# A change to a kernel

A Trainium2 kernel in raw Bass. Each change is traced through the code before it is run; then its result is given, and at the end why.

## The inputs

The reference program's inputs, by name, type and shape:

~~~text
x: float32 [16, 64, 256]
ctx_2048: float32 [16, 64, 256]
pos_BxS2: int32 [16, 64]
itok_BxS_4096_4607: int32 [16, 64]
mask_1xSxS2_ff0: float32 [1, 64, 64]
g_xattn: float32 [4]
g_ffn: float32 [4]
L0_xattn_Wi: float32 [768, 16]
L0_xattn_bi: float32 [16]
L0_xattn_Wf: float32 [768, 16]
L0_xattn_bf: float32 [16]
L0_xattn_ln_scale: float32 [256]
L0_ffn_w_gate: float32 [1024, 256]
L0_ffn_w_up: float32 [1024, 256]
L0_ffn_w_down: float32 [256, 1024]
L1_xattn_Wq: float32 [64, 64]
L1_xattn_bq: float32 [64]
L1_xattn_Wk: float32 [64, 64]
L1_xattn_bk: float32 [64]
L1_xattn_Wv: float32 [64, 64]
L1_xattn_bv: float32 [64]
L1_xattn_Wo: float32 [64, 64]
L1_xattn_bo: float32 [64]
L1_ffn_router_w: float32 [256, 8]
L1_ffn_gate_w: float32 [8, 256, 512]
L1_ffn_up_w: float32 [8, 256, 512]
L1_ffn_down_w: float32 [8, 512, 256]
L2_xattn_Wq: float32 [256, 2048]
L2_xattn_bq: float32 [2048]
L2_xattn_Wk: float32 [256, 512]
L2_xattn_bk: float32 [512]
L2_xattn_Wv: float32 [256, 512]
L2_xattn_bv: float32 [512]
L2_xattn_Wo: float32 [2048, 256]
L2_xattn_qn_w: float32 [128]
L2_xattn_kn_w: float32 [128]
L2_ffn_gate_w: float32 [16, 256]
L2_ffn_expert_up_w: float32 [16, 352, 256]
L2_ffn_expert_down_w: float32 [16, 256, 176]
L2_ffn_shared_up_w: float32 [704, 256]
L2_ffn_shared_down_w: float32 [256, 352]
L3_xattn_Wq: float32 [2048, 256]
L3_xattn_Wk: float32 [512, 256]
L3_xattn_Wv: float32 [512, 256]
L3_xattn_Wo: float32 [256, 2048]
L3_xattn_q_norm_w: float32 [128]
L3_xattn_k_norm_w: float32 [128]
L3_ffn_w_gate_up: float32 [2048, 256]
L3_ffn_w_proj: float32 [256, 1024]
~~~

## The kernel

This version passes the check below. Parts that the changes do not touch are left out, as marked.

~~~python
from contextlib import ExitStack
import numpy as np
import concourse.bass as bass
from concourse import mybir
F32 = mybir.dt.float32
BF16 = mybir.dt.bfloat16
I32 = mybir.dt.int32
ALU = mybir.AluOpType
ACT = mybir.ActivationFunctionType
AX = mybir.AxisListType
P = 128
B, S, D = 16, 64, 256
N = B * S
NT = N // P
KC = D // P
HALF = N // 2
LN_EPS = 1e-5
ROUND = 12582912.0
# ... lines 19 to 22 left out
        self.sem, self.n = sem, 0
# ... lines 24 to 29 left out
        self.nc, self.at, self.end = nc, start, end
    def __call__(self, name, shape, dt):
        size = int(np.prod(shape[1:])) * (2 if dt == BF16 else 4)
        self.at = (self.at + 63) // 64 * 64
# ... lines 34 to 37 left out
class Turn:
    def __init__(self, sem, start):
        self.sem, self.start = sem, start
    def at(self, n):
        return self.sem, self.start + n
# ... lines 43 to 47 left out
def program(nc, a):
    ctx = ExitStack()
    with ctx:
        def sb(name, shape, dt=F32):
            return ctx.enter_context(nc.sbuf_tensor(name, shape, dt))
        def sem(name):
            return ctx.enter_context(nc.semaphore(name))
        xt = sb("x_tok", [P, NT, D])
        yt = sb("y_tok", [P, NT, D])
# ... lines 57 to 62 left out
        identb = sb("ident_bf16", [P, P], BF16)
# ... lines 64 to 81 left out
        ps = ctx.enter_context(nc.psum_tensor("psum", [P, 8, 512], F32))
        psb = ps[:, :, :].bitcast(BF16)
        dve_step, act_step, pool_step = Chain(sem("dve_step")), Chain(sem("act_step")), Chain(sem("pool_step"))
# ... lines 85 to 88 left out
        l0_ln = Turn(sem("l0_ln_scales_ready"), 0)
        y_ready = sem("y_ready")
# ... lines 91 to 97 left out
        def done(eng, last=None):
# ... lines 99 to 102 left out
            eng.sem_inc(stage_done, 1)
# ... lines 104 to 122 left out
        def ln_tiles(e, first, last):
            own = slice(first, last)
# ... lines 125 to 132 left out
            for i in range(first, last):
                e.tensor_scalar(yt[:, i, :], xt[:, i, :], mv[:, i, 0:1], rstd[:, i:i + 1],
                                ALU.subtract, ALU.mult).then_inc(y_ready, 1)
        def ln_shift(e, first, last, ready):
            own = slice(first, last)
# ... lines 138 to 142 left out
            e.scalar_tensor_tensor(shift[:, own], mv[:, own, 0], -1.0, rstd[:, own], ALU.mult, ALU.mult).then_inc(ready.sem, 1)
        def ln_scales(e, first, last, ready):
            for i in range(first, last):
                ins = e.bn_stats(st6[:, i, :], xt[:, i, :])
            dve_step(e, ins)
            ln_shift(e, first, last, ready)
        def ln_normalised(e, first, last):
            for i in range(first, last):
                e.activation(yt[:, i, :], xt[:, i, :], ACT.Identity, scale=rstd[:, i:i + 1], bias=shift[:, i:i + 1]).then_inc(y_ready, 1)
        def ln_dve(e):
            ln_tiles(e, 0, NT)
        def turn_pe(e, turn, src, ln=0, bank=0):
            for b in range(4):
                cc, th = b % 2, b // 2
                for j in range(4):
                    if ln:
                        e.wait_ge(y_ready, NT * (ln - 1) + 4 * th + j + 1)
                    ins = e.transpose(ps[:, bank + b, j * P:(j + 1) * P], src[:, 4 * th + j, cc * P:(cc + 1) * P], identf[:, :])
                ins.then_inc(yT_ps, 1)
        def turn_pe_routed(e, src, ln, route):
            def turned(b, first, last):
                cc, th = b % 2, b // 2
                for j in range(first, last):
                    e.wait_ge(y_ready, NT * (ln - 1) + 4 * th + j + 1)
# ... lines 167 to 176 left out
        def turn_act(e, turn, hi, bank=0):
            for b in range(4):
                cc, th = b % 2, b // 2
                e.wait_ge(yT_ps, 4 * turn + b + 1)
                e.activation(hi[:, cc, th * HALF:(th + 1) * HALF], ps[:, bank + b, :], ACT.Copy).then_inc(yTh_ready, 1)
        def turn_dve(e, turn, hi, lo, bank=0):
            for b in range(4):
                cc, th = b % 2, b // 2
# ... lines 185 to 187 left out
            e.sem_inc(yTl_ready, 1)
# ... lines 189 to 191 left out
        def dense(e, bank, turns, src=None):
            for _ in range(turns):
                e.matmul(ps[:, bank, :], identf[:, :], ct[:, 0:2, :] if src is None else src, start=True, stop=True, skip_group_check=True)
# ... lines 195 to 204 left out
        def setup_pe(e):
            e.wait_ge(loaded, LOADED)
            turn_pe(e, 0, ct)
            e.sem_inc(stage_done, 1)
        def setup_act(e):
# ... lines 210 to 212 left out
            e.sem_inc(stage_done, 1)
        def setup_dve(e):
# ... lines 215 to 221 left out
            ln_shift(e, 0, NT, l0_ln)
            e.wait_ge(loaded, LOADED)
            dve_step(e, e.tensor_copy(identb[:, :], identf[:, :]))
            e.sem_inc(stage_done, 1)
        def setup_pool(e):
            e.sem_inc(stage_done, 1)
        A2_EARLY_V = 4
        A2_TOTALS = dict(weights_loaded=16, wo_loaded=16, tables_loaded=64, tokens_in_psum=8, tokens_ready=8,
                         q_in_psum=32, q_squared=32, q_read=0, q_ready=32, squares_in_psum=32, squares_read=8, q_rstd_ready=8,
                         k_in_psum=NT + A2_EARLY_V, k_squared=8, k_read=8, k_sums_ready=8, k_rstd_ready=8, k_normed=8, kT_in_psum=8, kT_ready=8,
                         v_in_psum=NT - A2_EARLY_V, v_ready=NT - A2_EARLY_V, scores_in_psum=16, scores_read=16, max_ready=16, exp_ready=16, sums_ready=16, probs_ready=16,
                         probsT_in_psum=16, probsT_ready=16, outT_in_psum=16, outT_ready=16, wo_in_psum=8, x_ready=8)
        attention_sems = {n: sem("attention_" + n) for n in A2_TOTALS}
        EARLY = dict(k_in_psum=4, k_squared=4, k_read=4, k_sums_ready=3, k_normed=6, kT_ready=1)
        NH0, DH0 = 16, 16
        L0_G, L0_T = 4, N // 4
        m = Map(nc, ARENA, END - 36 * 1024)
        wg = m("l0_gate_w", [P, 6, 64], F32)
        wgh = m("l0_gate_w_hi", [P, 6, 64], BF16)
        wgl = m("l0_gate_w_lo", [P, 6, 64], BF16)
        l0bi = m("l0_bias", [P, 2], F32)
        l0rows = m("l0_rows", [P, 2, L0_T], F32)
        l0hm = m("l0_head_masks", [P, 2], F32)
        l0k = m("l0_part_factors", [P, 3], F32)
# ... lines 246 to 257 stand in the diff
        PP = m("l0_rhs_parts", [96, N], BF16)
        RH = m("l0_rhs_blocks", [96, 16, N], BF16)
        va = m("l0_values_1", [P, NT, NH0, DH0 + 1], F32)
        Hs = m("l0_h", [P, NT, NH0, DH0 + 1], F32)
# ... lines 262 to 268 stand in the diff
        l0n = m("l0_norms", [P, L0_U, 2 * NH0], F32)
        l0mu = m("l0_means", [P, L0_U, 2 * NH0], F32)
# ... lines 271 to 275 left out
        l0_g = sem("logits_in_psum")
        l0_f = sem("gate_input_ready")
# ... lines 278 to 283 stand in the diff
        l0_s = sem("l0_scores_in_psum")
        l0_p = sem("l0_decay_ready")
        l0_c = sem("l0_c_ready")
        l0_h = sem("l0_h_in_psum")
        l0_hs = sem("l0_h_ready")
# ... lines 289 to 294 stand in the diff
        l0_rs = attention_sems["k_sums_ready"]
        def l0_sync(e):
            e.dma_start(wg[:, :, :], a["l0_gates"].rearrange("(k p) n -> p k n", p=P)).then_inc(l0_in, 16)
            e.dma_start(l0bi[:, :], a["l0_bias"]).then_inc(l0_in, 16)
            e.dma_start(l0rows[:, :, :], a["l0_rows"].unsqueeze(0).broadcast_to([P, 2, L0_T])).then_inc(l0_in, 16)
            e.dma_start(l0hm[:, :], a["l0_head_masks"]).then_inc(l0_in, 16)
            e.dma_start(l0k[:, :], a["l0_part_factors"]).then_inc(l0_in, 16)
            e.dma_start(l0dl[:, :], a["l0_delta"]).then_inc(l0_in, 16)
# ... lines 303 to 316 left out
        def l0_pe(e):
# ... lines 318 to 320 left out
            def gate_part(bank, cols, first, last, hi, lo):
                for kc in range(first, last):
                    for n, (wt, xx) in enumerate(((wgh, hi), (wgl, hi), (wgh, lo))):
                        for g in range(L0_G):
                            ins = e.matmul(ps[32 * g:32 * g + 32, bank, 0:L0_T], wt[:, kc, cols], xx[:, kc % KC, g * L0_T:(g + 1) * L0_T],
                                           start=(kc == KC and n == 0), stop=(kc == KC - 1 and n == 2), skip_group_check=True, tile_position=(0, 32 * g))
                return ins
            for bank, cols in ((0, slice(32, 64)), (1, slice(0, 32))):
# ... lines 329 to 333 left out
            for c in range(2):
                ins = e.transpose(ps[:, 4, c * P:(c + 1) * P], MLD[:, c * P:(c + 1) * P], identf[:, :])
            ins.then_inc(l0_m, 1)
            dense(e, 6, 6)
# ... lines 338 to 343 stand in the diff
                    e.matmul(ps[:, c, :], identb[:, :], l0cm[:, :], start=True, stop=False, skip_group_check=True)
                    for b2 in range(2):
                        b = 2 * i + b2
                        ins = e.matmul(ps[64 * b2:64 * b2 + 64, c, :], LH[:, 64 * b:64 * b + 64],
                                       RH[:, 8 * c:8 * c + 8, 64 * b:64 * b + 64],
                                       start=False, stop=True, skip_group_check=True)
                ins.then_inc(l0_arg, 1)
            def scores(i):
                if i:
                    e.wait_ge(l0_c, i)
                else:
                    e.wait_ge(l0_e, 1)
                    e.wait_ge(l0_qb, 4)
                    e.wait_ge(l0_ql, 4)
                for hh in range(2):
                    for n, (kk, q) in enumerate(((cTh, Qh), (cTl, Qh), (cTh, Ql))):
                        for g in range(4):
                            r = slice(32 * g, 32 * g + 32)
                            for b2 in range(2):
                                t = slice(64 * (2 * i + b2), 64 * (2 * i + b2) + 64)
                                ins = e.matmul(ps[64 * b2:64 * b2 + 64, 2 + g, hh * P:(hh + 1) * P], kk[r, hh, t], q[r, hh, :, t],
                                               start=(n == 0), stop=(n == 2), skip_group_check=True, tile_position=(32 * g, 64 * b2))
                ins.then_inc(l0_s, 1)
            def heads_out(i):
                if i == 0:
                    e.wait_ge(l0_va, 2)
                e.wait_ge(l0_c, i + 1)
                if i >= 2:
                    e.wait_ge(l0_hs, i - 1)
                for h in range(NH0):
# ... lines 374 to 380 stand in the diff
                    ins = e.matmul(ps[:, 7, 500:503], onesf[:, :], f0c[:, 0:3], start=True, stop=True, skip_group_check=True)
# ... lines 382 to 394 stand in the diff
            ln_normalised(e, 0, NT)
            turn_act(e, 1, yTh, 4)
            e.wait_ge(l0_in, L0_IN)
            def q_by_head(n):
                cc, h2 = n // 2, n % 2
                e.activation(Qh[:, cc, h2, :], yTh[:, cc, :], ACT.Copy, scale=l0hm[:, h2:h2 + 1]).then_inc(l0_qb, 1)
# ... lines 401 to 403 left out
            act_step(e, e.activation(T_[:, 0:1], l0bi[:, 1:2], ACT.Exp))
            e.wait_ge(l0_g, 1)
            act_step(e, e.activation(T_[:, :], ps[:, 0, 0:L0_T], ACT.Abs, bias=l0bi[:, 1:2]))
            e.sem_inc(l0_f, 1)
            act_step(e, e.activation(T_[:, :], T_[:, :], ACT.Exp, scale=-1.0))
            e.activation(T_[:, :], T_[:, :], ACT.Ln, bias=1.0).then_inc(l0_l, 1)
            q_by_head(2)
# ... lines 411 to 416 stand in the diff
                e.activation(f0q[:, n, :], f0w[:, n, :], ACT.Abs, accum_out=f0c[:, n:n + 1]).then_inc(f0_r, 1)
                if n == 2:
                    e.wait_ge(f0_r, 3)
                    e.sem_inc(f0_su, 1)
            def f0_scaled(n):
                e.wait_ge(f0_sc, 1)
                e.activation(f0w[:, n, :], f0w[:, n, :], ACT.Identity, scale=f0c[:, 6 + n:7 + n], bias=f0c[:, 10:11]).then_inc(f0_r, 1)
            def f0_ternary(n):
                e.wait_ge(f0_r, 4 + n)
                e.activation(f0q[:, n, :], f0w[:, n, :], ACT.Sign, bias=f0c[:, 11:12]).then_inc(f0_q, 1)
            def squares(u):
                e.wait_ge(l0_d, u + 1)
# ... lines 429 to 439 stand in the diff
                    f0_scaled(i - 4)
                if i >= 3 and i % 2:
# ... lines 442 to 447 stand in the diff
            finish(e, 2)
        def l0_dve(e):
            e.memset(f0c[:, 10:11], ROUND)
            dve_step(e, e.memset(f0c[:, 11:12], -ROUND))
# ... lines 452 to 456 left out
            for n in range(4):
                cc, h2 = n // 2, n % 2
                e.tensor_scalar(Ql[:, cc, h2, :], yTl[:, cc, :], l0hm[:, h2:h2 + 1], None, ALU.mult).then_inc(l0_ql, 1)
# ... lines 460 to 466 left out
            dve_step(e, e.tensor_tensor_scan(M_[:, :], l0rows[:, 1, :], A_[:, :], 0.0, ALU.add, ALU.max))
            dve_step(e, e.tensor_tensor(MLD[:, :], F_[:, :], M_[:, :], ALU.add))
            e.sem_inc(l0_md, 1)
            for src, dst in ((A_, AP_), (M_, MP_)):
                rest = src
                for part in range(3):
                    dve_step(e, e.tensor_copy(dst[:, part, :], rest[:, :]))
                    if part < 2:
                        dve_step(e, e.tensor_tensor(E_[:, :], rest[:, :], dst[:, part, :], ALU.subtract))
                        rest = E_
            def parts(g):
                own, t = slice(32 * g, 32 * g + 32), slice(g * L0_T, (g + 1) * L0_T)
# ... lines 479 to 495 stand in the diff
                    dve_step(e, e.tensor_scalar(f0c[:, 3:6], ps[:, 7, 500:503], 1.0 / (FF0 * D), 1e-5, ALU.mult, ALU.max))
                    dve_step(e, e.reciprocal(f0c[:, 6:9], f0c[:, 3:6]))
                    e.sem_inc(f0_sc, 1)
                e.tensor_copy(Hs[:, i, :, :], ps[:, 6 + i % 2, 0:272].rearrange("p (h d) -> p h d", h=NH0)).then_inc(l0_hs, 1)
            by_head = "p (t h) -> p t h"
            def centred(u):
                two = slice(2 * u, 2 * u + 2)
                nn, mu = (t[:, u, :].rearrange(by_head, t=2) for t in (l0n, l0mu))
                hv, den = Hs[:, two, :, 0:DH0], Hs[:, two, :, DH0]
# ... lines 505 to 514 left out
            def variances(u):
# ... lines 516 to 521 left out
                e.sem_inc(l0_vr, 1)
            def residual(u):
                two = slice(2 * u, 2 * u + 2)
# ... lines 525 to 537 left out
            for i in range(NT):
# ... lines 539 to 541 left out
                if i % 2 == 0 and i // 2 + 1 < L0_G:
                    parts(i // 2 + 1)
                if i >= 2 and i % 2 == 0:
                    centred(i // 2 - 1)
                if i >= 3 and i % 2:
# ... lines 547 to 552 stand in the diff
            variances(L0_U - 1)
            residual(L0_U - 1)
            finish(e, 2)
# ... lines 556 to 568 left out
        f0x = m("f0_x_int", [P, NT, D], BF16)
        f0xT = m("f0_xT_int", [P, KC, N], BF16)
# ... lines 571 to 578 left out
        f0k = m("f0_token_factors", [P, 3, NT], F32)
        f0hd = sb("f0_hadamard", [P, P])
        f0c = sb("f0_scalars", [P, 32])
        f0m = sb("f0_absmax", [P, 4 * NT])
        f0_in = sem("f0_loaded")
        f0_q = sem("f0_weights_ready")
# ... lines 585 to 587 left out
        f0_r = attention_sems["k_normed"]
        f0_k = attention_sems["kT_ready"]
        f0_x = sem("tokens_encoded")
        f0_xp = sem("tokensT_in_psum")
        f0_xT = sem("tokensT_ready")
# ... lines 593 to 603 left out
        f0_zt = sem("interT_ready")
        f0_o = sem("down_in_psum")
        f0_ou = sem("f0_x_ready")
# ... lines 607 to 627 stand in the diff
                                       start=(kc == 0), stop=(kc == KC - 1))
                ins.then_inc(f0_gu, 1)
            def inter_turned(i):
                e.wait_ge(f0_bf, i + 1)
                if i:
# ... lines 633 to 638 stand in the diff
            def hadamard(i):
                e.wait_ge(f0_te, i + 1)
                if i:
# ... lines 642 to 645 left out
            def z_turned(i):
                e.wait_ge(f0_z, i + 1)
                e.wait_ge(f0_te, min(i + 2, NT))
                for j in range(FJ):
                    ins = e.transpose(psb[:, 6, j * P:(j + 1) * P], f0zq[:, i % 2, j * P:(j + 1) * P], identb[:, :])
                ins.then_inc(f0_ztp, 1)
            def down(i):
                if i == 0:
                    e.wait_ge(f0_q, 3)
# ... lines 655 to 658 left out
                for j in range(FJ):
                    ins = e.matmul(ps[:, 0, 0:D], f0zT[:, i % 2, j, :], f0q[:, 2, j * D:(j + 1) * D], start=(j == 0), stop=(j == FJ - 1))
                ins.then_inc(f0_o, 1)
# ... lines 662 to 667 stand in the diff
                if f0_tile(n, 0) is not None:
                    inter_turned(n)
                if f0_tile(n, 2) is not None:
                    down(n - 2)
                if f0_tile(n, 0) is not None:
                    hadamard(n)
# ... lines 674 to 686 stand in the diff
            def interT(i):
                e.wait_ge(f0_tp, i + 1)
                if i >= 2:
                    e.wait_ge(f0_zp, i - 1)
                e.activation(f0T[:, i % 2, :, :].rearrange("p j t -> p (j t)"), ps[:, 6:8, :].rearrange("p a b -> p (a b)"), ACT.Copy).then_inc(f0_te, 1)
            def rounded(i):
# ... lines 693 to 695 left out
                e.activation(f0z32[:, i % 2, :], ps[:, 4:6, :].rearrange("p a b -> p (a b)"), ACT.Identity,
                             scale=f0m[:, 24 + i:25 + i], bias=f0c[:, 10:11]).then_inc(f0_rd, 1)
            def zT(i):
                e.wait_ge(f0_ztp, i + 1)
                if i >= 2:
                    e.wait_ge(f0_o, i - 1)
                e.activation(f0zT[:, i % 2, :, :].rearrange("p j t -> p (j t)"), psb[:, 6, :], ACT.Copy).then_inc(f0_zt, 1)
# ... lines 703 to 710 stand in the diff
                    interT(n)
# ... lines 712 to 737 stand in the diff
                if i >= 2:
                    e.wait_ge(f0_tp, i - 1)
                e.scalar_tensor_tensor(f0A[:, i % 2, :], ps[:, 2:4, :].rearrange("p a b -> p (a b)"), f0c[:, 4:5], f0s[:, i % 2, :],
                                       ALU.mult, ALU.mult).then_inc(f0_us, 1)
            def butterflies(i):
# ... lines 743 to 748 left out
                v, w = (t.rearrange("p (a two c) -> p a two c", a=2, two=2) for t in (f0B[:, :], u))
# ... lines 750 to 754 left out
            def z_scale(i):
# ... lines 756 to 760 left out
                e.tensor_scalar(zs, zs, f0k[:, 2, i:i + 1], None, ALU.mult).then_inc(f0_zs, 1)
                dve_step(e, e.tensor_scalar(zm, zm, f0c[:, 9:10], None, ALU.mult))
            def z_int(i):
# ... lines 764 to 766 left out
                e.tensor_scalar(f0zq[:, i % 2, :], f0z32[:, i % 2, :], -ROUND, 127.0, ALU.add, ALU.min).then_inc(f0_z, 1)
# ... lines 768 to 770 left out
            for n in F0_STEPS:
# ... lines 772 to 776 left out
                    z_int(n - 1)
                if f0_tile(n, 2) is not None:
# ... lines 779 to 784 stand in the diff
            finish(e, 3)
        NH1, DH1, T1 = 16, 8, D
# ... lines 787 to 859 left out
        for own in (lambda what: what in C1_BANK6, lambda what: what not in C1_BANK6):
# ... lines 861 to 889 left out
        def c1_pe(e):
# ... lines 891 to 893 left out
            def project(what, i):
# ... lines 895 to 898 left out
                else:
                    w, src = (0, yt) if what == "q" else (2, ct)
                    if what == "q":
                        e.wait_ge(y_ready, 2 * NT + i + 1)
# ... lines 903 to 927 left out
            def scores(n):
                u, r = n // 4, slice(32 * (n % 4), 32 * (n % 4) + 32)
                if n >= 3:
                    e.wait_ge(c1_mx, n - 2)
                for qt in range(2):
                    ins = e.matmul(ps[:, c1_score_bank(n), qt * T1:(qt + 1) * T1], c1QK[r, u % 3, 0, qt * P:(qt + 1) * P], c1QK[r, u % 3, 1, :],
                                   start=True, stop=True, tile_position=(32 * (n % 4), 0))
                ins.then_inc(c1_sm, 1)
# ... lines 936 to 995 left out
        def c1_act(e):
            def stacks(u):
# ... lines 998 to 1000 left out
                e.activation(c1QK[:, u % 3, :, :], ps[:, 6, :].rearrange("p (r t) -> p r t", r=2), ACT.Copy).then_inc(c1_qk, 1)
            def queries_with_max(u):
# ... lines 1003 to 1005 left out
                e.activation(c1Q4[:, u % 2, :], ps[:, 7, 0:T1], ACT.Copy).then_inc(c1_read, 1)
            def exponentials(n):
# ... lines 1008 to 1010 left out
                e.activation(c1P[:, n % 8, :, :], ps[:, 2 + n % 2, :].rearrange("p (k t) -> p k t", k=2), ACT.Exp,
                             scale=float(1.0 / np.sqrt(np.float32(DH1)))).then_inc(c1_p, 1)
            def outT(i):
# ... lines 1014 to 1016 left out
                e.activation(c1N[:, :, :], ps[:, 4, :].rearrange("p (r t) -> p r t", r=2), ACT.Copy).then_inc(c1_ev, 1)
            def rows(i):
# ... lines 1019 to 1021 left out
                e.activation(c1ND[:, :, :], ps[:, 7, :].rearrange("p (r t) -> p r t", r=2), ACT.Copy).then_inc(c1_read, 1)
            def gated(i):
# ... lines 1024 to 1026 left out
                e.activation(c1T[:, :], ps[:, 7, 0:T1], ACT.Identity, scale=gates[:, 1:2], bias=c1b[:, 5:6]).then_inc(c1_read, 1)
# ... lines 1028 to 1047 left out
        def c1_dve(e):
# ... lines 1049 to 1053 left out
            e.sem_inc(c1_z, 1)
            def project(what, i):
                e.wait_ge(c1_jobs_full, c1_events[what, i])
                if what == "v":
# ... lines 1058 to 1063 left out
                    for half in range(2):
                        own = slice(8 * half, 8 * half + 8)
                        ins = e.tensor_tensor(c1v[:, i % 2, :, own, 16 * half:16 * half + DH1], vv[:, :, own, :], bc(bv[:, own, :], 1, 2), ALU.add)
                    dve_step(e, ins)
                    e.sem_inc(c1_jobs_read, 1)
                    e.sem_inc(c1_vr, 1)
# ... lines 1070 to 1077 left out
            def invert(i, part):
                own = slice(part * P, (part + 1) * P)
# ... lines 1080 to 1082 left out
                e.reciprocal(c1D[:, own], c1ND[:, 1, own]).then_inc(c1_iv, 1)
            def max_columns(u):
# ... lines 1085 to 1091 left out
                e.sem_inc(c1_mc, 1)
            for n in range(C1_SLOTS):
# ... lines 1094 to 1097 left out
                if n < H1:
                    e.wait_ge(c1_sm, n + 1)
                    e.tensor_reduce(c1M[:, u % 2, j, :], ps[:, c1_score_bank(n), :].rearrange("p (q t) -> p q t", q=2), AX.X, ALU.max).then_inc(c1_mx, 1)
# ... lines 1101 to 1110 left out
        def c1_pool(e):
# ... lines 1112 to 1128 left out
            for half in range(2):
                e.memset(c1v[:, :, :, 8 * half:8 * half + 8, 16 * half + DH1:16 * half + 2 * DH1].rearrange("p b k h d -> p (b k) h d"), 1.0).then_inc(c1_vz, 1)
# ... lines 1131 to 1161 left out
        FI = 1024
# ... lines 1163 to 1183 left out
        f3_q = Turn(l0_lh, L0_G)
# ... lines 1185 to 1191 left out
        m1_one = Turn(f0_x, 2)
        m1_cnt = Turn(f0_tot, 0)
# ... lines 1194 to 1201 stand in the diff
        m1_hp = Turn(f0_ztp, NT)
        m1_ht = Turn(f0_zt, NT)
        m1_dn = Turn(f0_o, NT)
        m1_ot = Turn(l0_h, NT)
# ... lines 1206 to 1217 left out
        def m1_sync(e, ahead):
# ... lines 1219 to 1230 left out
            e.dma_start(trig_pos, a["itok"].unsqueeze(0).broadcast_to([P, N])).then_inc(trig_in, 16)
# ... lines 1232 to 1247 left out
        def m1_pe(e, context_pe):
            def route(half):
                e.wait_ge(yTh_ready, 8 + 2 * half + 2)
# ... lines 1251 to 1260 left out
            def tile_turned(t):
                e.wait_ge(m1_yl[t // 5], 16)
                if t:
                    e.wait_ge(*m1_xt.at(t))
# ... lines 1265 to 1267 left out
                if q is not None:
# ... lines 1269 to 1271 left out
                    for k in range(4):
                        j = 4 * (q % 2) + k
                        at_ = j * D + (q // 2 % 2) * P if q < 8 else (k % 2) * FI + (2 * (q - 8) + k // 2) * P
                        ins = e.transpose(psb[:, 0, 512 + k * P:512 + (k + 1) * P], f3t[q // 4 % 2][:, at_:at_ + P], identb[:, :])
                ins.then_inc(m1_xp.sem, 1)
            def gate_up(t):
                own = e.value_load(m1ei[0:1, t:t + 1], min_val=0, max_val=7 * W1)
                e.wait_ge(*m1_xt.at(t + 1))
# ... lines 1280 to 1320 left out
        def m1_act(e, context_act):
            for b in range(4):
                cc, th = b % 2, b // 2
                e.wait_ge(yT_ps, 8 + b + 1)
                e.activation(m1yT[:, cc, th * HALF:(th + 1) * HALF], ps[:, b, :], ACT.Copy).then_inc(yTh_ready, 1)
            def f3_part(n):
                r, part = n // 3, n % 3
                if part == 0:
# ... lines 1329 to 1331 left out
                    e.activation(f3b, f3w, ACT.Copy).then_inc(f3_b.sem, 1)
# ... lines 1333 to 1339 left out
            e.activation(m1pr[:, :], m1mx[:, :], ACT.Exp, scale=-1.0).then_inc(m1_ex.sem, 1)
            for n in range(3):
                f3_part(n)
            def hT(t):
# ... lines 1344 to 1346 left out
                e.activation(m1hT[:, t % 2, :, :], ps[:, 5, :].rearrange("p (c t) -> p c t", c=4), ACT.Copy).then_inc(m1_ht.sem, 1)
            def sines(x):
# ... lines 1349 to 1351 left out
                e.activation(trig_red[:, x, :], trig_red[:, x, :], ACT.Sin, bias=trig_q[:, 0:1], scale=-1.0).then_inc(trig_sc.sem, 1)
# ... lines 1353 to 1369 left out
        def m1_dve(e):
            ln_tiles(e, NT - 1, NT)
            e.sem_inc(yTl_ready, 1)
# ... lines 1373 to 1380 left out
            e.sem_inc(m1_mx.sem, 1)
# ... lines 1382 to 1385 left out
            e.sem_inc(m1_one.sem, 1)
# ... lines 1387 to 1398 left out
            e.sem_inc(m1_slot.sem, 1)
# ... lines 1400 to 1403 left out
            e.sem_inc(m1_slot.sem, 1)
# ... lines 1405 to 1430 left out
            def angles(x, h):
                own = slice(h * HALF, (h + 1) * HALF)
# ... lines 1433 to 1448 left out
                if h:
                    e.sem_inc(trig_f, 1)
            def tile_copied(t):
                e.wait_ge(*m1_xp.at(t + 1))
                q = f3_chunk(t)
                if q is not None:
                    if q % 4 == 0 and q:
                        e.wait_ge(f3_st, 16 * (q // 4))
                    e.tensor_copy(f3o[:, 512 * (q % 4):512 * (q % 4 + 1)], psb[:, 0, 512:1024]).then_inc(f3_te.sem, 1)
                if t >= 2:
                    e.wait_ge(*m1_gu.at(t - 1))
                e.tensor_copy(m1xT[:, t % 2, :, :], ps[:, 0, 0:D].rearrange("p (c t) -> p c t", c=KC)).then_inc(m1_xt.sem, 1)
# ... lines 1461 to 1487 left out
        def m1_pool(e):
            e.wait_ge(m1_zero, 16)
            e.wait_ge(*m1_slot.at(1))
            e.wait_ge(y_ready, 4 * NT)
            for i in range(NT):
                e.indirect_dma_start(a["m1_rows"], bass.IndirectOffsetOnAxis(m1pi[:, i:i + 1], 0), yt[:, i, :], None).then_inc(m1_out, 16)
# ... lines 1494 to 1540 left out
        a2_kp, a2_k2, a2_kr, a2_ks, a2_rk, a2_kn = (a2_sem("k_in_psum"), a2_sem("k_squared"), a2_sem("k_read"), a2_sem("k_sums_ready"),
                                                    a2_sem("k_rstd_ready"), a2_sem("k_normed"))
# ... lines 1543 to 1566 left out
        def a2_tokens_turned(e, src, r):
            for b in range(4):
                cc, th = b % 2, b // 2
# ... lines 1570 to 1574 left out
        def a2_tokens_copied(e, r):
            for b in range(4):
                cc, th = b % 2, b // 2
# ... lines 1578 to 1591 left out
        def a2_context_act(e):
            a2_tokens_copied(e, 0)
            for x in range(NT + A2_EARLY_V):
                i, r = x % NT, x // NT
                own = a2v[:, i, :, :].rearrange("p j d -> p (j d)") if r else a2kw[:, i, :]
                e.wait_ge(*a2_kp.at(x + 1))
                e.activation(own, ps[:, x % 4, :], ACT.Copy).then_inc(a2_cr.sem, 1)
        def a2_pe(e):
            def scores(w):
                i, hb = w // 2, w % 2
                e.wait_ge(*a2_kT.at(i + 1))
                e.wait_ge(*a2_q.at(4 * i + 2 * hb + 2))
                if w:
                    e.wait_ge(*a2_sd.at(w))
                for p_ in range(4):
                    for b2 in range(2):
                        j, c = 2 * hb + p_ // 2, b2 * 256 + (p_ % 2) * P
                        o = p_ * P + b2 * S
                        ins = e.matmul(ps[:, 0, o:o + S], a2qT[:, i % 2, j, c:c + P], a2kt[:, i % 2, j, b2 * S:(b2 + 1) * S], start=True, stop=True)
                ins.then_inc(a2_s.sem, 1)
# ... lines 1612 to 1654 left out
            def out_and_squares(n):
# ... lines 1656 to 1666 left out
                for k in range(4):
                    if g is not None:
                        b2, p_ = k // 2, 2 * (g % 4) + k % 2
                        at_ = D + (p_ // 4) * 8 + (p_ % 4) * 2 + b2
# ... lines 1671 to 1704 left out
        def a2_act(e):
# ... lines 1706 to 1721 left out
            def exponentials(w):
                e.wait_ge(*a2_mx.at(w + 1))
                for c in range(8):
                    own = a2sc[:, w % 3, c * S:(c + 1) * S]
# ... lines 1726 to 1865 left out
        PLACES = CHOICES * NT
# ... lines 1867 to 1955 left out
        def m2_sync(e, ahead):
# ... lines 1957 to 1968 left out
            for b in range(4):
                at_ = M2_BACK + 8 * b * P
# ... lines 1971 to 1977 left out
        def m2_pe(e):
# ... lines 1979 to 2001 left out
            def shared_down(n):
                s, half = n // 2, n % 2
# ... lines 2004 to 2042 left out
            def gate_up(t):
                own = e.value_load(m2oi[0:1, t:t + 1], min_val=0, max_val=(EXPERTS - 1) * M2_E)
# ... lines 2045 to 2084 left out
        def m2_act(e):
            for th in range(2):
                own = slice(th * HALF, (th + 1) * HALF)
# ... lines 2088 to 2124 left out
            for i in range(NT):
                if i % 2 == 0:
                    e.wait_ge(*m2_bl[i // 2].at(16))
                for c in (2, 3):
                    own = m2bk[:, CHOICES * i + c, :]
# ... lines 2130 to 2133 left out
        def m2_dve(e):
# ... lines 2135 to 2211 left out
            for half in range(2):
                own = slice(half * PLACES // 2, (half + 1) * PLACES // 2)
# ... lines 2214 to 2371 left out
        a3_kp, a3_k2, a3_kr, a3_ks, a3_rk, a3_kn = (a3_sem("k_in_psum"), a3_sem("k_squared"), a3_sem("k_read"), a3_sem("k_sums_ready"), a3_sem("k_rstd_ready"),
                                                    a3_sem("k_normed"))
# ... lines 2374 to 2401 left out
        def a3_pe(e):
            def tokens_turned(src, r):
                for b in range(4):
                    cc, th = b % 2, b // 2
# ... lines 2406 to 2410 left out
            def scores(u):
                b, hb = u // 2, u % 2
                i, b2 = b // 2, b % 2
                e.wait_ge(*a3_kT.at(b + 1))
                e.wait_ge(*a3_q.at(4 * i + 2 * hb + 2))
                if u >= 2:
                    e.wait_ge(*a3_ex.at(u - 1))
                for p_ in range(4):
                    j, c = 2 * hb + p_ // 2, b2 * 256 + (p_ % 2) * P
                    ins = e.matmul(ps[:, u % 2, p_ * P:(p_ + 1) * P], a3qT[:, i % 2, j, c:c + P], a3kt[:, b % 3, j, :], start=True, stop=True)
                ins.then_inc(a3_s.sem, 1)
# ... lines 2422 to 2465 left out
            def out_and_squares(n):
# ... lines 2467 to 2477 left out
                for k in range(4):
                    if g is not None:
                        b2, p_ = k // 2, 2 * (g % 4) + k % 2
                        at_ = D + b2 * 8 + p_
# ... lines 2482 to 2517 left out
        def a3_act(e):
            for r in range(2):
                for b in range(4):
                    cc, th = b % 2, b // 2
# ... lines 2522 to 2543 left out
            def exponentials(u):
# ... lines 2545 to 2547 left out
                for p_ in range(4):
                    c = (u % 4) * 4 + p_
                    ins = e.activation(a3sc[:, u % 3, p_ * P:(p_ + 1) * P], ps[:, u % 2, p_ * P:(p_ + 1) * P], ACT.Exp, bias=a3mx[:, u % 3, p_:p_ + 1],
                                       scale=a3rq[:, u // 4 % 2, c:c + 1], accum_out=a3sm[:, u % 3, p_:p_ + 1])
# ... lines 2552 to 2729 left out
        def f3_pe(e):
# ... lines 2731 to 2746 left out
            def body(it):
                fresh = isinstance(it, int)
                for n_ in range(F3_STEPS):
                    n, half = F3_STEPS * it + n_, n_ % 2
# ... lines 2751 to 2990 left out
~~~

## The check

Each version is built for the chip and then run in the instruction-level simulator with its race detector on. The run must end, and the outputs must be finite and agree with the reference within bounds. A version can fail by a data race, a semaphore race, a deadlock, NaN or inf, wrong values, a read of memory that it has not written, or a refusal by the build. The simulator fills memory that was never written with NaN and refuses most reads of bytes that still belong to an earlier tile.

## Change 1, to the kernel above

~~~diff
--- before.py
+++ after.py
@@ -246,12 +246,11 @@
         l0dl = m("l0_delta", [96, 16], F32)
         l0cm = m("l0_causal", [P, 512], BF16)
         lnsc = m("l0_ln_scale", [P, D], F32)
-        T_ = m("l0_softplus", [P, L0_T], F32)
+        T_ = m("l0_softplus_then_max_log_d", [P, L0_T], F32)
         E_ = m("l0_rest", [P, L0_T], F32)
         F_ = m("l0_logf_cum", [P, L0_T], F32)
         A_ = m("l0_a", [P, L0_T], F32)
-        M_ = m("l0_cummax", [P, L0_T], F32)
-        MLD = m("l0_max_log_d", [P, L0_T], F32)
+        M_, MLD = m("l0_cummax", [P, L0_T], F32), T_
         AP_ = m("l0_a_parts", [P, 3, L0_T], BF16)
         MP_ = m("l0_cummax_parts", [P, 3, L0_T], BF16)
         LH = m("l0_lhs_parts", [96, N], BF16)
@@ -262,7 +261,8 @@
         Qh = m("l0_q_by_head_hi", [P, KC, 2, N], BF16)
         Ql = m("l0_q_by_head_lo", [P, KC, 2, N], BF16)
         Pm = m("l0_decay", [P, 2, 4, 256], F32)
-        Cm = m("l0_c", [P, 4, 256], F32)
+        Cm = m("l0_c", [P, 2, 4, 256], F32)
+        L0_ON_ACT = (10, 11, 12, 13, 14, 15)
         fl = m("l0_norm_floor", [P, 2, L0_G, 32], F32)
         L0_U = NT // 2
         sq = m("l0_squares", [P, 2 * NH0, DH0], F32)
@@ -278,6 +278,8 @@
         l0_l = sem("gate_exp_ready")
         l0_md = sem("l0_mld_ready")
         l0_lh = sem("l0_parts_ready")
+        l0_pp = sem("l0_rhs_parts_ready")
+        l0_ra = sem("l0_rhs_blocks_ready")
         l0_qb = sem("l0_q_by_head_ready")
         l0_ql = sem("l0_q_by_head_lo_ready")
         l0_arg = sem("l0_arg_in_psum")
@@ -289,6 +291,7 @@
         l0_m = sem("l0_mld_in_psum")
         l0_e = sem("l0_norm_floor_ready")
         l0_va = sem("l0_values_ready")
+        f0_ln = Turn(l0_ln.sem, 1)
         l0_d = attention_sems["k_in_psum"]
         l0_sq = attention_sems["k_squared"]
         l0_vr = attention_sems["k_read"]
@@ -338,6 +341,7 @@
             def decays(i):
                 if i % 2 == 0:
                     e.wait_ge(l0_lh, i // 2 + 1)
+                    e.wait_ge(l0_ra, len(L0_ON_ACT) * (i // 2 + 1))
                 if i:
                     e.wait_ge(l0_p, i)
                 for c in range(2):
@@ -374,7 +378,7 @@
                     g, at_ = h % 8 // 2, 64 * (2 * (h // 8) + h % 2)
                     for b2 in range(2):
                         r = slice(64 * b2, 64 * b2 + 64)
-                        ins = e.matmul(ps[r, 6 + i % 2, 17 * h:17 * h + 17], Cm[r, g, at_:at_ + 64],
+                        ins = e.matmul(ps[r, 6 + i % 2, 17 * h:17 * h + 17], Cm[r, i % 2, g, at_:at_ + 64],
                                        va[r, i, h, :], start=True, stop=True, skip_group_check=True)
                 if i == 3:
                     e.wait_ge(f0_su, 1)
@@ -382,13 +386,16 @@
                 ins.then_inc(l0_h, 1)
             decays(0)
             scores(0)
+            decays(1)
             for i in range(NT):
                 if i + 1 < NT:
-                    decays(i + 1)
+                    scores(i + 1)
                 heads_out(i)
-                if i + 1 < NT:
-                    scores(i + 1)
+                if i + 2 < NT:
+                    decays(i + 2)
             finish(e, 2, e.matmul(ps[:, 0, 0:1], identb[:, :], identb[:, 0:1], start=True, stop=True))
+        def l0_rhs(h, t):
+            return RH[:, 4 * (h % 8 // 2) + 2 * (h // 8) + h % 2, t]
         def l0_act(e):
             e.activation(va[:, :, :, 0:DH0], ct[:, :, :].rearrange("p t (h d) -> p t h d", h=NH0), ACT.Copy).then_inc(l0_va, 1)
             e.wait_ge(*l0_ln.at(1))
@@ -411,6 +418,11 @@
             q_by_head(3)
             e.wait_ge(l0_m, 1)
             e.activation(fl[:, :, :, :].rearrange("p c g r -> p (c g r)"), ps[:, 4, 0:L0_T], ACT.Exp, scale=-1.0).then_inc(l0_e, 1)
+            def rhs_blocks(g):
+                t = slice(g * L0_T, (g + 1) * L0_T)
+                e.wait_ge(l0_pp, g + 1)
+                for h in L0_ON_ACT:
+                    e.activation(l0_rhs(h, t), PP[:, t], ACT.Copy, scale=l0dl[:, h:h + 1]).then_inc(l0_ra, 1)
             def f0_sum(n):
                 if n == 0:
                     e.wait_ge(f0_in, 64)
@@ -429,11 +441,14 @@
                 if u:
                     e.wait_ge(l0_vr, u)
                 e.activation(sq[:, :, :].rearrange("p (t h) d -> p t h d", t=2), Hs[:, 2 * u:2 * u + 2, :, 0:DH0], ACT.Square).then_inc(l0_sq, 1)
+            rhs_blocks(0)
             for i in range(NT):
                 e.wait_ge(l0_arg, i + 1)
                 if i >= 2:
                     e.wait_ge(l0_c, i - 1)
                 e.activation(Pm[:, i % 2, :, :].rearrange("p a b -> p (a b)"), ps[:, 0:2, :].rearrange("p a b -> p (a b)"), ACT.Exp).then_inc(l0_p, 1)
+                if i % 2 == 0 and i // 2 + 1 < L0_G:
+                    rhs_blocks(i // 2 + 1)
                 if i < 3:
                     f0_sum(i)
                 if 4 <= i < 7:
@@ -442,6 +457,8 @@
                     squares(i // 2 - 1)
                 if 5 <= i < 7:
                     f0_ternary(i - 5)
+            e.wait_ge(*f0_ln.at(1))
+            ln_normalised(e, 0, 4)
             squares(L0_U - 1)
             f0_ternary(2)
             e.wait_ge(l0_p, NT)
@@ -479,17 +496,20 @@
                 for src, dst, k1, k2 in ((MP_, PP, 2, 0), (AP_, LH, 0, 1)):
                     for part in range(3):
                         ins = e.tensor_scalar(dst[32 * part:32 * part + 32, t], src[own, part, :], l0k[own, k1:k1 + 1], l0k[own, k2:k2 + 1], ALU.mult, ALU.add)
-                dve_step(e, ins)
+                    dve_step(e, ins)
+                    if dst is PP:
+                        e.sem_inc(l0_pp, 1)
                 for h in range(NH0):
-                    ins = e.tensor_scalar(RH[:, 4 * (h % 8 // 2) + 2 * (h // 8) + h % 2, t], PP[:, t], l0dl[:, h:h + 1], None, ALU.mult)
+                    if h not in L0_ON_ACT:
+                        ins = e.tensor_scalar(l0_rhs(h, t), PP[:, t], l0dl[:, h:h + 1], None, ALU.mult)
                 dve_step(e, ins)
                 e.sem_inc(l0_lh, 1)
             def products(i):
                 e.wait_ge(l0_s, i + 1)
                 e.wait_ge(l0_p, i + 1)
-                if i:
-                    e.wait_ge(l0_h, i)
-                e.scalar_tensor_tensor(Cm[:, :, :], ps[:, 2:6, 0:256], 0.25, Pm[:, i % 2, :, :], ALU.mult, ALU.mult).then_inc(l0_c, 1)
+                if i >= 2:
+                    e.wait_ge(l0_h, i - 1)
+                e.scalar_tensor_tensor(Cm[:, i % 2, :, :], ps[:, 2:6, 0:256], 0.25, Pm[:, i % 2, :, :], ALU.mult, ALU.mult).then_inc(l0_c, 1)
             def copied(i):
                 e.wait_ge(l0_h, i + 1)
                 if i == 3:
@@ -547,6 +567,7 @@
                     variances(i // 2 - 1)
                 if i >= 4 and i % 2 == 0:
                     residual(i // 2 - 2)
+            ln_scales(e, 0, 4, f0_ln)
             copied(NT - 1)
             centred(L0_U - 1)
             residual(L0_U - 2)
@@ -607,21 +628,32 @@
         def f0_tile(n, lag):
             return n - lag if 0 <= n - lag < NT else None
         F0_STEPS = range(-1, NT + 3)
+        F0_TURNS = 3
         def f0_pe(e):
-            dense(e, 7, 7)
-            e.wait_ge(f0_x, 2)
-            for cc in range(KC):
-                for i in range(NT):
-                    ins = e.transpose(psb[:, cc, i * P:(i + 1) * P], f0x[:, i, cc * P:(cc + 1) * P], identb[:, :])
+            dense(e, 7, 3)
+            e.wait_ge(f0_x, 1)
+            for i in range(4):
+                for cc in range(KC):
+                    at_ = cc * 256 + i % 2 * P
+                    ins = e.transpose(psb[:, i // 2, at_:at_ + P], f0x[:, i, cc * P:(cc + 1) * P], identb[:, :])
+                if i % 2:
+                    ins.then_inc(f0_xp, 1)
+            e.wait_ge(f0_q, 2)
+            def last_tokens_turned():
+                e.wait_ge(f0_x, 2)
+                for i in range(4, NT):
+                    for cc in range(KC):
+                        at_ = cc * HALF + (i - 4) * P
+                        ins = e.transpose(psb[:, 7, at_:at_ + P], f0x[:, i, cc * P:(cc + 1) * P], identb[:, :])
                 ins.then_inc(f0_xp, 1)
-            e.wait_ge(f0_xT, KC)
-            e.wait_ge(f0_q, 2)
             def gate_or_up(i, r):
                 if i:
                     e.wait_ge((f0_si, f0_us)[r], i)
                 if r == 0 and i >= 4:
                     e.wait_ge(f0_ou, i - 3)
                 for half in range(2):
+                    if r == 0 and i in (0, 4):
+                        e.wait_ge(f0_xT, 1 + half if i == 0 else F0_TURNS)
                     for kc in range(KC):
                         at_ = kc * FF0 + half * 512
                         ins = e.matmul(ps[:, 2 * r + half, :], f0xT[:, kc, i * P:(i + 1) * P], f0q[:, r, at_:at_ + 512],
@@ -633,6 +665,7 @@
                     e.wait_ge(f0_te, i)
                 if i >= 2:
                     e.wait_ge(f0_zt, i - 1)
+                    e.wait_ge(f0_xT, F0_TURNS)
                 for j in range(FJ):
                     ins = e.transpose(ps[:, 6 + j // 4, (j % 4) * P:(j % 4 + 1) * P], f0C[:, i % 2, j * P:(j + 1) * P], identf[:, :])
                 ins.then_inc(f0_tp, 1)
@@ -662,6 +695,8 @@
             for n in F0_STEPS:
                 if f0_tile(n, 2) is not None:
                     z_turned(n - 2)
+                    if n == 2:
+                        last_tokens_turned()
                 if f0_tile(n, -1) is not None:
                     gate_or_up(n + 1, 0)
                     gate_or_up(n + 1, 1)
@@ -674,13 +709,16 @@
             finish(e, 3, e.matmul(ps[:, 7, 0:1], identb[:, :], identb[:, 0:1], start=True, stop=True))
         def f0_act(e):
             e.activation(f0c[:, 15:16], f0c[:, 10:11], ACT.Silu)
-            for cc in range(KC):
-                e.wait_ge(f0_xp, cc + 1)
-                e.activation(f0xT[:, cc, :], psb[:, cc, :], ACT.Copy).then_inc(f0_xT, 1)
+            for two in range(2):
+                e.wait_ge(f0_xp, two + 1)
+                e.activation(f0xT[:, :, 256 * two:256 * two + 256], psb[:, two, 0:512].rearrange("p (c t) -> p c t", c=KC), ACT.Copy).then_inc(f0_xT, 1)
+            def last_tokensT():
+                e.wait_ge(f0_xp, F0_TURNS)
+                e.activation(f0xT[:, :, HALF:N], psb[:, 7, :].rearrange("p (c t) -> p c t", c=KC), ACT.Copy).then_inc(f0_xT, 1)
             def silu(i):
                 e.wait_ge(f0_gu, 2 * i + 1)
-                if i == 0:
-                    e.wait_ge(f0_k, 1)
+                if i in (0, 4):
+                    e.wait_ge(f0_k, 1 + i // 4)
                 if i >= 2:
                     e.wait_ge(f0_us, i - 1)
                 e.activation(f0s[:, i % 2, :], ps[:, 0:2, :].rearrange("p a b -> p (a b)"), ACT.Silu, scale=f0k[:, 0, i:i + 1]).then_inc(f0_si, 1)
@@ -703,8 +741,13 @@
             for n in F0_STEPS:
                 if f0_tile(n, 2) is not None:
                     zT(n - 2)
+                    if n == 2:
+                        last_tokensT()
                 if f0_tile(n, -1) is not None:
                     silu(n + 1)
+                    if n == -1:
+                        e.wait_ge(*f0_ln.at(2))
+                        ln_normalised(e, 4, NT)
                 if f0_tile(n, 1) is not None:
                     rounded(n - 1)
                 if f0_tile(n, 0) is not None:
@@ -712,26 +755,28 @@
             e.wait_ge(f0_zt, NT)
             finish(e, 3)
         def f0_dve(e):
-            ln_dve(e)
             mx, inv = f0m[:, 0:NT], f0m[:, NT:2 * NT]
-            e.wait_ge(y_ready, 2 * NT)
-            dve_step(e, e.tensor_reduce(mx, yt[:, :, :], AX.X, ALU.max, apply_absolute_value=True))
-            dve_step(e, e.tensor_scalar(mx, mx, 1e-5, None, ALU.max))
-            dve_step(e, e.reciprocal(inv, mx))
-            dve_step(e, e.tensor_scalar(inv, inv, 128.0, None, ALU.mult))
-            dve_step(e, e.tensor_scalar(mx, mx, 1.0 / 128, None, ALU.mult))
-            e.sem_inc(f0_x, 1)
-            for i in range(NT):
-                ins = e.tensor_scalar(yt[:, i, :], yt[:, i, :], inv[:, i:i + 1], ROUND, ALU.mult, ALU.add)
-            dve_step(e, ins)
-            dve_step(e, e.tensor_scalar(f0x[:, :, :], yt[:, :, :], -ROUND, 127.0, ALU.add, ALU.min))
-            e.sem_inc(f0_x, 1)
-            e.tensor_scalar(f0k[:, 0, :], mx, f0c[:, 3:4], None, ALU.mult)
-            e.tensor_scalar(f0k[:, 1, :], mx, 1.0 / 32, None, ALU.mult)
-            e.tensor_scalar(f0k[:, 2, :], mx, 4.0, None, ALU.mult)
+            def encoded(first):
+                own = slice(first, first + 4)
+                e.wait_ge(y_ready, NT + first + 4)
+                dve_step(e, e.tensor_reduce(mx[:, own], yt[:, own, :], AX.X, ALU.max, apply_absolute_value=True))
+                dve_step(e, e.tensor_scalar(mx[:, own], mx[:, own], 1e-5, None, ALU.max))
+                dve_step(e, e.reciprocal(inv[:, own], mx[:, own]))
+                dve_step(e, e.tensor_scalar(inv[:, own], inv[:, own], 128.0, None, ALU.mult))
+                for i in range(first, first + 4):
+                    ins = e.tensor_scalar(yt[:, i, :], yt[:, i, :], inv[:, i:i + 1], ROUND, ALU.mult, ALU.add)
+                dve_step(e, ins)
+                dve_step(e, e.tensor_scalar(f0x[:, own, :], yt[:, own, :], -ROUND, 127.0, ALU.add, ALU.min))
+                e.sem_inc(f0_x, 1)
+                dve_step(e, e.tensor_scalar(mx[:, own], mx[:, own], 1.0 / 128, None, ALU.mult))
+                e.tensor_scalar(f0k[:, 0, own], mx[:, own], f0c[:, 3:4], None, ALU.mult)
+                e.tensor_scalar(f0k[:, 1, own], mx[:, own], 1.0 / 32, None, ALU.mult)
+                dve_step(e, e.tensor_scalar(f0k[:, 2, own], mx[:, own], 4.0, None, ALU.mult))
+                e.sem_inc(f0_k, 1)
+            encoded(0)
+            ln_scales(e, 4, NT, f0_ln)
             dve_step(e, e.tensor_scalar(f0c[:, 9:10], f0c[:, 5:6], gates[:, 4:5], None, ALU.mult))
             dve_step(e, e.tensor_scalar(f0c[:, 9:10], f0c[:, 9:10], 1.0 / 128, None, ALU.mult))
-            e.sem_inc(f0_k, 1)
             def inter(i):
                 e.wait_ge(f0_gu, 2 * i + 2)
                 e.wait_ge(f0_si, i + 1)
@@ -779,6 +824,8 @@
                     residual(n - 2)
                 if f0_tile(n, -1) is not None:
                     butterflies(n + 1)
+                if n == 0:
+                    encoded(4)
             e.wait_ge(f0_ou, NT)
             finish(e, 3)
         def f0_pool(e):
@@ -1194,8 +1241,8 @@
         m1_slot = Turn(f0_sc, 1)
         m1_out = sem("m1_rows_scattered")
         m1_yl = [sem(f"m1_rows_loaded{i}") for i in range(3)]
-        m1_xp = Turn(f0_xp, KC)
-        m1_xt = Turn(f0_xT, KC)
+        m1_xp = Turn(f0_xp, F0_TURNS)
+        m1_xt = Turn(f0_xT, F0_TURNS)
         m1_gu = Turn(f0_gu, 2 * NT)
         m1_si = Turn(f0_si, NT)
         m1_h = Turn(f0_us, NT)
~~~

### Trace

1. The diff in order.
 - MLD becomes T_; Cm gains a two-slot axis (net map growth 4 KiB less 1 KiB).
 - New semaphores l0_pp and l0_ra, new Turn f0_ln on l0_ln.sem with start 1.
 - PE: decays waits l0_ra, heads_out reads Cm[i % 2], and the loop order changes.
 - ACT: rhs_blocks writes six heads of RH; ln_normalised(0, 4) is added.
 - DVE: parts posts l0_pp, products waits l0_h one trip later, ln_scales(0, 4) is added.
 - f0_pe: token transposes into banks 0 and 1, later bank 7; f0_xT and f0_xp now total 3.
 - f0_act: copies of those banks, silu waits f0_k 1 and 2, ln_normalised(4, NT) is added.
 - f0_dve: encoded(0) and encoded(4); each posts f0_x and f0_k.
 - m1_xp and m1_xt start at F0_TURNS.

2. MLD over T_. Could MLD be written while T_ is still needed? The last ACT write is the Ln posting l0_l. On DVE, MLD is written after the chained scan into M_, from F_ and M_ only. The lines between l0_l and the scan are left out, but the printed MLD write follows dve_step on the scan, so earlier DVE reads have finished. Space cannot be summed, because ARENA is not printed.

3. RH. `rhs_blocks(g)` waits l0_pp g+1, which follows dve_step on the PP writes. For h=10 the index is 4+2+0=6, and the sixteen indices are distinct, so ACT and DVE share no block. decays(0) waits l0_ra 6, decays(2) 12, decays(6) 24; each call of rhs_blocks posts 6. l0dl is covered by ACT's `e.wait_ge(l0_in, L0_IN)`. Copy with a per-partition scale on 96 partitions is a legal ACT operand, since ACTIVATE accepts a pointer scale.

4. Does the new PE order hang? PE: decays(0), scores(0), decays(1) waiting l0_p 1, scores(1) waiting l0_c 1, heads_out(0), decays(2) waiting l0_p 2, l0_lh 2 and l0_ra 12. ACT posts l0_p 1 before rhs_blocks(1); DVE runs parts(1) at i=0, after products(0) if that call is in the left-out lines there. Middle trip: products(3) waits l0_h 2 (heads_out(1)), issued before scores(3). At i=6 PE issues scores(7) and heads_out(6), and no decays(8). No cycle.

5. Cm slots. products(2) rewrites slot 0 and waits l0_h 1, meaning heads_out(0) has read it. products(7) waits l0_h 6, covering heads_out(5) in slot 1. Closed.

6. Layer-norm counts. l0_ln.sem is 1 after setup, 2 after `ln_scales(e, 0, 4, f0_ln)`, 3 after the f0 call; ACT waits f0_ln.at(1)=2 and at(2)=3. y_ready is 8 after l0's own norm, 12 after tiles 0 to 3 and 16 after the rest; encoded(0) waits 12, encoded(4) waits 16, and c1 starts from 2*NT. Residuals of tiles 0 to 3 run at i=4 and i=6 on DVE, ahead of ln_scales; their bodies are left out.

7. f0 banks. Transposes for i=0,1 land in bank 0, for i=2,3 in bank 1; columns reach 256+128+128=512 bf16. gate_or_up(0,0) writes bank 0 after f0_xT 1 and bank 1 after f0_xT 2, so each bank has been copied out first. Tiles 1 to 3 read columns below 512, covered by f0_xT 2.

8. Bank 7 at n=2. Could the late transposes meet interT(1)? z_turned(0) waits `f0_te` min(2, 8)=2, so interT(1) is done. inter_turned(2) then waits f0_xT 3, so last_tokensT has read bank 7. gate_or_up(4,0) waits f0_xT 3. For progress, last_tokens_turned needs f0_x 2 from encoded(4) at DVE n=0, which needs y_ready 16 from ACT at n=-1 after silu(0), which needs f0_k 1 from encoded(0). No cycle.

9. Totals of semaphores reused by later stages. f0_x still totals 2, matching `m1_one = Turn(f0_x, 2)`. f0_xp gets 1+1+1=3 and f0_xT 2+1=3, matching F0_TURNS. l0_lh still totals 4.

10. What of f0_k? `f0_k = attention_sems["kT_ready"]`. Before, a single `e.sem_inc(f0_k, 1)` ran. Now it stands inside encoded, which runs for first=0 and first=4, so the total is 2. The shared counts are recorded in `EARLY = dict(k_in_psum=4, k_squared=4, k_read=4, k_sums_ready=3, k_normed=6, kT_ready=1)`. Does EARLY match real counts? k_normed=6 is f0_r's 3 sums plus 3 scalings; k_in_psum=4 is one post per u in L0_U; kT_ready=1 was the single post. No hunk touches EARLY, so kT_ready stays 1 against 2 posts.

11. The consequence in attention. The construction of a2_sem is left out, but the earlier count of exactly 1 shows what kT_ready=1 offsets. a2's scores(w) executes `e.wait_ge(*a2_kT.at(i + 1))`. For i=0 that asks for 1+1=2, which f0_k has already reached before a2 begins. For i=1 it asks for 3, reached when tile 0 is posted; for i=7, 9, reached at tile 6. Each wait is met one tile early.

12. Does another printed wait order the read of `a2kt[:, i % 2, j, ...]`? scores also waits a2_q.at(4*i + 2*hb + 2), which concerns a2qT, and a2_sd.at(w), which concerns earlier scores. Neither names the kT copy. The engines are unsynchronised except through semaphores, as the Trainium skill's architecture page says, so the matmul reading a2kt is left unordered with the copy that writes it. a3's waits on the same semaphore would be one early too if its starts are built from the same counts.

13. Weighing. The l0 and f0 hunks close on printed waits. The one surviving fault is certain by count: f0_k posts 2 where the later stage subtracts 1. With a race detector, the first report expected is a2kt read by PE with nothing ordering its write. Unwritten bytes or wrong values would be the same fault seen later, and a hidden ordering through a2_q is the main way it could escape.

Verdict before the run: it fails with a data race (chance of passing: 6 in 100).

### Result

The version failed with a data race.

~~~text
RaceCondition: Single-core race (core 0)
READ(a2_kT_152) without proper synchronization with prior op WRITE(a2_kT_152) which is Activation instruction #410, but this READ is only synchronized with Activation instructions through #408.
Prior Instruction I-11280 : ACT Activation wait:S[attention_kT_in_psum]>=1 out=[dt.float32@a2_kT_152_set:[[1024, 128], [1, 512]]] in=[dt.float32@psum_set+2560:[[4096, 128], [1, 512]], 0, dt.float32@a2_columns_161_set+18:[[32, 128], [1, 1]], 0] func=ActivationFunctionType.Copy  update:S[attention_kT_ready]++1
Current Instruction I-5072 :  PE Matmult wait:S[attention_q_ready]>=2 out=[dt.float32@psum_set:[[4096, 128], [1, 64]]] in=[dt.float32@a2_kT_152_set:[[1024, 128], [1, 64]], dt.float32@a2_qT_153_set:[[4096, 128], [1, 128]]] start_tensor_calc=True stop_tensor_calc=True tile_size=(128, 128) tile_position=(0, 0) 
~~~

## Trying a fix

Steps 10 and 11 found this. The message's READ of a2_kT_152, a PE Matmult, is synchronized only through Activation #408, short of WRITE #410, which updates attention_kT_ready. The likely offset EARLY must count both f0_k posts; correcting kT_ready there keeps encoded in halves.

~~~diff
--- before.py
+++ after.py
@@ -233,5 +233,5 @@
                          probsT_in_psum=16, probsT_ready=16, outT_in_psum=16, outT_ready=16, wo_in_psum=8, x_ready=8)
         attention_sems = {n: sem("attention_" + n) for n in A2_TOTALS}
-        EARLY = dict(k_in_psum=4, k_squared=4, k_read=4, k_sums_ready=3, k_normed=6, kT_ready=1)
+        EARLY = dict(k_in_psum=4, k_squared=4, k_read=4, k_sums_ready=3, k_normed=6, kT_ready=2)
         NH0, DH0 = 16, 16
         L0_G, L0_T = 4, N // 4
~~~

With kT_ready=2 the first a2 wait asks for 3, which two f0_k posts cannot meet without the copy of tile 0. If a3's starts come from the same table, they move too. The count is exact, so no wait should starve, and no space changes. The remaining risk is a second fault hidden behind this race, or a left-out start that is written as a number. Chance of passing: 88 in 100.

The patched version passed the check.

The pass confirms that `EARLY` feeds the start of the attention wait, which the try could only call likely, `a2_sem` being left out. The patch cures the fault: the wait now counts the post of its own tile's copy. It gives up no part of the change and adds no wait. The pass shows no second fault behind the race, but does not prove each hunk alone; the patched version was not run on a chip.

## Why change 1 failed

The deciding rule comes from the code: where a later stage reuses a semaphore, a recorded offset below the posts already made lets a wait pass without the post it is meant for, which races where nothing else orders the two accesses. Before the change, one post of `f0_k` and `kT_ready=1` agreed, so each wait in `scores` counted its own tile's copy.

A chip could be harmed too: the Trainium skill's architecture page says engines synchronise only through semaphores, so the matmul can read whatever the slot held before its tile's keys are written. That is not run.

The trace in hindsight. The verdict before the run was right, by the right cause. Step 10 decided it, and steps 11 and 12 carried it to `scores`; all three hold.

Step 11 inferred the start of `a2_kT` from the earlier count of 1, since the helper is left out; the message and the pass of the patched version, which changes one number, bear that out. Step 13's doubt about `a2_q` is settled too: the reported matmul waits on `attention_q_ready` and is still unordered.

Step 10's "one post per u in L0_U" and step 4's place of products(0) rest on left-out lines. What the old offset did to a3 was not shown by any run.

To carry over. When a change alters how often a stage posts a semaphore that a later stage reuses, recount the posts and compare them with the recorded start offset, here `EARLY`.
